# A change to a kernel

A Trainium2 kernel in raw Bass. Each change is traced through the code before it is run; then its result is given, and at the end why.

## The inputs

The reference program's inputs, by name, type and shape:

~~~text
x: float32 [6250, 128]
src: int32 [200000]
dst: int32 [200000]
edge_type_2: int32 [200000]
edge_type_64: int32 [200000]
edge_weight: float32 [200000]
L0_gnn_W_self: float32 [128, 128]
L0_gnn_b_self: float32 [128]
L0_gnn_W_msg: float32 [128, 128]
L0_gnn_b_msg: float32 [128]
L0_gnn_rel_emb: float32 [64, 128]
L1_gnn_W0: float32 [128, 128]
L1_gnn_b0: float32 [128]
L1_gnn_W1: float32 [128, 128]
L1_gnn_b1: float32 [128]
L1_gnn_attention: float32 [2, 4, 32]
L1_gnn_scale: float32 [2, 4, 32]
L1_gnn_offset: float32 [2, 4, 32]
L2_gnn_W_data: float32 [128, 128]
L2_gnn_b_data: float32 [128]
L2_gnn_W_control: float32 [128, 128]
L2_gnn_b_control: float32 [128]
L2_gnn_W_self: float32 [128, 128]
L2_gnn_b_self: float32 [128]
L3_gnn_W: float32 [128, 128]
L3_gnn_b: float32 [128]
~~~

## The kernel

This version passes the check below. Parts that the changes do not touch are left out, as marked.

~~~python
import concourse.bass as bass
from concourse import mybir
from contextlib import ExitStack
from collections import namedtuple
P = 128
ALU = mybir.AluOpType
ACT = mybir.ActivationFunctionType
AX = mybir.AxisListType
F32 = mybir.dt.float32
F32R = mybir.dt.float32r
BF16 = mybir.dt.bfloat16
I32 = mybir.dt.int32
# ... lines 13 to 15 left out
QUAD = 4
# ... lines 17 to 24 left out
NTE = 50
# ... lines 26 to 28 left out
def gnn_four_layers_kernel(nc, t, out):
# ... lines 30 to 34 left out
    NT = -(-N // P)
# ... lines 36 to 52 left out
    with ExitStack() as ctx:
        def sb(name, shape, dt, c=ctx):
            return c.enter_context(nc.sbuf_tensor(name, shape, dt))
        def sem(name, c=ctx):
            return c.enter_context(nc.semaphore(name))
        def ps(name, shape, c, dt=F32):
            return c.enter_context(nc.psum_tensor(name, shape, dt))
# ... lines 60 to 81 left out
        ident_f = sb("ident_f", [P, P], F32)
# ... lines 83 to 88 left out
        B = sb("B", [P, NT, P], F32)
        terms_at = nc.sbuf_base
        SUMS_BYTES = -(-NT * XW * 4 // 32) * 32
        ROW = 2 * P + 2
        terms = sb("terms", [P, (SUMS_BYTES + NT * ROW * 4) // 2], BF16)
        X = terms[:, 0:NT * 3 * P].rearrange("p (t s d) -> p t s d", s=3, d=P)
# ... lines 95 to 105 left out
        with ExitStack() as c1:
# ... lines 107 to 109 left out
            iota_1 = sb("iota_1", [P, 16], BF16, c1)
            tri_b = sb("tri_b", [P, P], BF16, c1)
            ones_b = sb("ones_b", [P, P], BF16, c1)
            ones_f = sb("ones_f", [P, P], F32, c1)
            zero_b = sb("zero_b", [P, P], BF16, c1)
            beyond = sb("beyond", [P, TOP * NX], BF16, c1)
            shut = sb("shut", [P, 1], F32, c1)
            second = sb("second", [P, 2, DIG // 2, 7, DIG, 2], BF16, c1)
            V = sb("V", [P, 3, 32 * 10, 2], BF16, c1)
            O = sb("O", [P, 2, 512], BF16, c1)
            R = sb("R", [P, 2, 512], BF16, c1)
            M = sb("M", [P, 512], BF16, c1)
            rank = sb("rank", [P, 2, 32], F32, c1)
            place = sb("place", [P, 2, 32, 2], BF16, c1)
            VO = sb("VO", [P, 2, 32 * 8 * DIG], BF16, c1)
            PM = sb("PM", [P, 2, 32, P], BF16, c1)
            ety64 = PM[:, :, :, :].rearrange("p h n w -> p (h n w)")[:, 0:2 * COLS].bitcast(I32)
            out_hot = sb("out_hot", [P, 2, 16, NTE + P + 2], BF16, c1)
            dego = sb("dego", [NT, P], F32, c1)
            degs = sb("degs", [P, NT], F32, c1)
            valid = sb("valid", [P, 2], F32, c1)
            total_of = sb("total_of", [P, 1], F32, c1)
            junk = out_hot[:, :, :, :].rearrange("p h n w -> p (h n w)")
            WT = sb("WT0", [P, 2, P], F32, c1)
            wnat = sb("wnat0", [P, 3, P], F32, c1)
            relT = sb("relT0", [P, REL], F32, c1)
            bias = sb("bias0", [P, 2, P], F32, c1)
            rel_r = sb("rel_r0", [REL, P], F32, c1)
            xT = sb("xT0", [P, P], F32, c1)
            msg = sb("msg0", [P, P], F32, c1)
            pR = [ps(f"pR{i}", [P, 512], c1) for i in range(2)]
            pV = [ps(f"pV{i}", [P, 512], c1) for i in range(2)]
            pD = ps("pD", [P, 512], c1)
            pL = ps("pL", [P, 3, P], c1)
# ... lines 144 to 153 stand in the diff
                if level == 2 and d == ND1 - 1:
                    w = 4
                if level == 3:
                    for j in range(min(TOP, NT - TOP * d)):
                        if j * NT // (2 * DIG) == part:
                            w, extra = 16, (TOP * d + j, j * NT // DIG % 2, j * NT % DIG)
                npos, ngrp, nf = ((8, 4, 8), (DIG, 2, 7), (DIG, 2, 6))[level - 1]
                return Unit(level, d, part, npos, ngrp, nf, w, extra)
            units = [unit_of(1, 0, n) for n in range(COLS // 32)]
            A_N = len(units)
            ready = {}
            for d in range(ND1 + 1):
                if d < ND1:
                    units += [unit_of(2, d, r) for r in range(DIG // 2)]
                    ready[d] = len(units)
                if d > 0:
                    units += [unit_of(3, d - 1, r) for r in range(DIG // 2 if d < ND1 else 2)]
# ... lines 171 to 177 stand in the diff
                i, sub = divmod(n - LIN_AT, 3)
                return (i, sub) if 0 <= i < NT else (None, None)
            def fields_of(n):
                u = units[n]
                held = u.nf + (2 if u.level == 1 else 1)
                return V[:, n % 3, 0:u.npos * u.ngrp * held, :].rearrange("p (f c) b -> p f c b", f=held)
            with nc.Block() as block:
# ... lines 185 to 188 left out
                def load_edges(eng, tl, name, done):
                    for a, b in by_sixteens(full):
                        eng.dma_start(tl[a:b, 0:COLS], t[name][a * COLS:b * COLS].rearrange("(p c) -> p c", c=COLS)).then_inc(done, 16)
                    if rest:
                        eng.dma_start(tl[full:full + 1, 0:rest], t[name][full * COLS:E].rearrange("(p c) -> p c", p=1)).then_inc(done, 16)
                @block.sync
                def _(sp):
                    sp.wait_ge(pads, 5)
                    for tl, name, done in ((esrc, "src", ends[0]), (edst, "dst", ends[1])):
                        load_edges(sp, tl, name, done)
# ... lines 199 to 201 left out
                    for j, w in enumerate(("L0_gnn_b_msg", "L0_gnn_b_self")):
                        sp.dma_start(bias[:, j, :], t[w].rearrange("(a n) -> a n", a=1).broadcast_to([P, P])).then_inc(s_load, 16)
                    sp.wait_ge(fields, FIELDS)
                    sp.wait_ge(prep, PREP)
                    sp.dma_start(edges_d.rearrange("(p c) f -> p (c f)", p=P), terms[:, 0:COLS * NF]).then_inc(s_stored, 16)
# ... lines 207 to 209 left out
                    for a, b in by_sixteens(last):
                        sp.dma_start(B[a:b, :, :], t["x"][a * NT:b * NT, :].rearrange("(p t) d -> p t d", t=NT)).then_inc(s_xin, 16)
                    sp.dma_start(B[last:P, 0:N - last * NT, :], t["x"][last * NT:N, :].rearrange("(p t) d -> p t d", p=P - last)).then_inc(s_xin, 16)
                @block.gpsimd
                def _(gp):
# ... lines 215 to 228 left out
                    gp.memset(ident_f[:, :], 0.0).then_inc(tri_made, 1)
                    gp.wait_ge(tri_made, 2)
                    gp.affine_select(out=ident_f[:, :], in_=ident_f[:, :], compare_op=ALU.not_equal, fill=1.0,
                                     base=0, pattern=[[-1, P]], channel_multiplier=1).then_inc(consts, 1)
                    gp.wait_ge(consts, 6)
                    gp.memset(B[96:P, N - (P - 1) * NT:NT, :], 0.0).then_inc(s_pad, 1)
                    gp.wait_ge(s_pad, 1)
                    gp.memset(ones_f[:, :], 1.0).then_inc(consts, 1)
# ... lines 237 to 242 left out
                    for d in range(ND1):
# ... lines 244 to 246 left out
                        gp.wait_ge(s_kind, 3 * d)
                        gp.tensor_scalar(high, kind, float(REL), -float(REL), ALU.is_ge, ALU.mult).then_inc(s_kind, 1)
                        gp.wait_ge(s_kind, 3 * d + 1)
                        gp.tensor_tensor(rel_p[:, a:b, :], twice(kind, b - a), twice(high, b - a), ALU.add).then_inc(s_kind, 1)
                        gp.wait_ge(s_kind, 3 * d + 2)
                        gp.tensor_scalar(kind, high, -1.0 / REL, None, ALU.mult).then_inc(s_kind, 1)
                    gp.wait_ge(s_kind, 3 * ND1)
                @block.scalar
                def _(act):
# ... lines 256 to 261 left out
                    act.activation(edges[:, :, F_SL], psrc, ACT.Copy, bias=1.0).then_inc(fields, 1)
                    act.activation(edges[:, :, F_TS], esrc, ACT.Copy).then_inc(fields, 1)
                    act.wait_ge(prep, 6)
                    act.activation(edges[:, :, F_DL], pdst, ACT.Copy, bias=1.0).then_inc(fields, 1)
                    act.activation(edges[:, :, F_TD], edst, ACT.Copy).then_inc(fields, 1)
                    act.wait_ge(prep, 11)
                    act.activation(edges[:, :, F_D1], psrc, ACT.Copy, bias=1.0).then_inc(fields, 1)
                    act.activation(edges[:, :, F_D2], pdst, ACT.Copy, bias=1.0).then_inc(fields, 1)
                    act.activation(edges[:, :, F_D3], edst, ACT.Copy, bias=1.0).then_inc(fields, 1)
                    def double(n):
                        u = units[n]
                        cols = u.npos * u.ngrp
                        if n >= 3:
                            act.wait_ge(s_val, n - 2)
                            act.wait_ge(s_outhot, 2 * min(n - 2, A_N))
                        if u.level == 1:
                            act.activation(fields_of(n), edges[:, u.part * 32:(u.part + 1) * 32, 0:10].rearrange("p c f -> p f c").unsqueeze(3).broadcast_to([P, 10, 32, 2]), ACT.Copy).then_inc(s_dup, 1)
                        elif u.level == 2:
                            act.wait_ge(s_ev, A_N)
                            held = first[:, u.d, :, :].rearrange("p f (a g) -> p (f a) g", g=DIG)[:, :, 2 * u.part:2 * u.part + 2]
                            act.activation(V[:, n % 3, 0:cols * 8, :].rearrange("p (a g) b -> p a g b", g=2), held.unsqueeze(3).broadcast_to([P, 8 * DIG, 2, 2]), ACT.Copy).then_inc(s_dup, 1)
                        else:
                            act.wait_ge(s_ev, ready[u.d])
                            held = second[:, u.d % 2, u.part, :, :, :].rearrange("p f a g -> p (f a g)")
                            act.activation(V[:, n % 3, 0:cols * 7, :], twice(held, cols * 7), ACT.Copy).then_inc(s_dup, 1)
                    def looked(n):
# ... lines 288 to 292 left out
                        act.activation(R[:, n % 2, 0:k], pR[n % 2][:, 0:k], ACT.Copy).then_inc(s_look, 1)
                    def paired(n):
# ... lines 295 to 299 left out
                        act.activation(place[:, n % 2, 0:cols, :], twice(rank[:, n % 2, 0:cols], cols), ACT.Copy).then_inc(s_pair, 1)
                    def evict(n):
# ... lines 302 to 304 left out
                        if u.level == 1:
                            there = first[:, :, :, 4 * u.part:4 * u.part + 4]
                            act.activation(there, got[:, :, 0:ND1, :].rearrange("p g b f -> p b f g"), ACT.Copy).then_inc(s_ev, 1)
                        elif u.level == 2:
                            if u.d >= 2:
                                act.wait_ge(s_dup, done_with[u.d - 2])
                            for g in range(2):
                                there = second[:, u.d % 2, 0:u.w // 2, :, 2 * u.part + g, :]
                                ins = act.activation(there, got[:, g, :, :].rearrange("p (a b) f -> p a f b", b=2), ACT.Copy)
                            ins.then_inc(s_ev, 1)
                        else:
                            for g in range(2):
# ... lines 317 to 323 left out
                                for col, k, at in pieces:
                                    part = got[:, g, at:at + k, :]
                                    act.activation(recs_v[:, col:col + k, :, 0:2], part[:, :, 0:2].unsqueeze(3).broadcast_to([P, k, 2, 2]), ACT.Copy, bias=-1.0)
                                    ins = act.activation(recs_v[:, col:col + k, :, 2:4].rearrange("p c k x -> p c x k"), part[:, :, 2:6].rearrange("p c (x k) -> p c x k", k=2), ACT.Copy)
                            ins.then_inc(s_ev, 1)
                    def weights_turned():
                        act.wait_ge(turned, 3)
                        act.activation(WT[:, :, :].rearrange("p w n -> p (w n)"), pW[:, 0:2 * P], ACT.Copy).then_inc(wt_made, 1)
                        act.activation(relT[:, :], pW[:, 2 * P:2 * P + REL], ACT.Copy).then_inc(wt_made, 1)
                    act.wait_ge(prep, PREP)
                    act.wait_ge(fields, FIELDS)
                    for a, b in phases:
# ... lines 336 to 338 left out
                        for n in range(a, b):
                            paired(n)
                            if n > a:
                                evict(n - 1)
                            if n + 1 < b:
                                looked(n + 1)
                            i, sub = slot_of(n)
                            if sub == 1:
                                act.wait_ge(s_tp, i + 1)
# ... lines 348 to 353 stand in the diff
                                weights_turned()
                            if n == A_N + 20 + 14:
                                act.wait_ge(s_deg, 4)
                                act.activation(degs[:, :], degs[:, :], ACT.Sqrt).then_inc(s_deg, 1)
                        evict(b - 1)
                @block.tensor
                def _(pe):
                    def count(n):
# ... lines 362 to 367 left out
                        pe.matmul(pR[n % 2][:, 0:k], tri_b[:, :], O[:, n % 2, 0:k], start=True, stop=False, skip_group_check=True)
                        for j in range(u.npos - 1):
                            m = u.npos - 1 - j
                            mm = pe.matmul(pR[n % 2][:, (j + 1) * row:k].rearrange("p (m r) -> p m r", r=row), ones_b[:, :],
                                           O[:, n % 2, j * row:(j + 1) * row].unsqueeze(1).broadcast_to([P, m, row]), start=False, stop=m == 1, skip_group_check=True)
                        mm.then_inc(s_cnt, 1)
                    def route(n):
# ... lines 375 to 381 left out
                        for g in range(u.ngrp):
                            for j in range(u.npos):
                                col = j * u.ngrp + g
                                mm = pe.matmul(pV[n % 2][:, g * row:(g + 1) * row].rearrange("p (f b) -> p f b", f=u.nf), PM[:, n % 2, col, :], values[:, :, col, :],
                                               start=j == 0, stop=j == u.npos - 1, skip_group_check=True)
                        mm.then_inc(s_out, 1)
                    def sources(n):
                        for h in range(2):
                            pe.wait_ge(s_outhot, 2 * n + h + 1)
                            for k in range(16):
                                mm = pe.matmul(pD[0:NT, 0:P], out_hot[:, h, k, 0:NT], out_hot[:, h, k, NTE + 1:NTE + 1 + P], start=n + h + k == 0,
                                               stop=n == A_N - 1 and h == 1 and k == 15, skip_group_check=True)
                            mm.then_inc(s_outadd, 1)
                    pe.wait_ge(consts, 11)
                    for a, b in phases:
                        count(a)
                        for n in range(a, b):
                            if n + 1 < b:
                                count(n + 1)
                            if n == A_N - 10:
                                pe.wait_ge(s_load, 16 * 5)
                                for w in range(2):
                                    pe.transpose(pW[:, w * P:(w + 1) * P], wnat[:, w, :], ident_f[:, :]).then_inc(turned, 1)
                                pe.transpose(pW[:, 2 * P:2 * P + REL], wnat[0:REL, 2, :], ident_f[0:REL, 0:REL]).then_inc(turned, 1)
                            if n == A_N + 4:
                                pe.wait_ge(wt_made, 2)
                                pe.matmul(pW[0:REL, 0:P], relT[:, :], WT[:, 0, :], start=True, stop=True).then_inc(s_wt, 1)
                            i, sub = slot_of(n)
                            if sub == 0:
                                pe.wait_ge(s_xin, XIN)
                                pe.wait_ge(s_xt, i)
                                pe.transpose(pL[:, 0, :], B[:, i, :], ident_f[:, :]).then_inc(s_tp, 1)
                            if sub == 1:
# ... lines 415 to 422 stand in the diff
                                pe.transpose(pW[:, P:P + NT], dego[:, :], ident_f[0:NT, 0:NT]).then_inc(s_deg, 1)
                            route(n)
                            if n < A_N:
                                sources(n)
                    pe.wait_ge(s_valid, 2)
                    for k in range(2):
                        mm = pe.matmul(pD[:, 0:1], ones_f[:, :], valid[:, k:k + 1], start=k == 0, stop=k == 1)
                    mm.then_inc(s_total, 1)
                @block.vector
                def _(v):
# ... lines 433 to 453 left out
                    v.tensor_scalar(pdst, pdst, DIG_SHIFT, None, ALU.logical_shift_right).then_inc(s_link, 1)
                    v.wait_ge(s_link, 1)
# ... lines 456 to 458 left out
                    link(v.tensor_tensor(ew, ew, edges[:, :, F_W], ALU.subtract))
                    link(v.tensor_copy(edges[:, :, F_W + 1], ew))
                    v.tensor_tensor(edges[:, :, F_W + 2], ew, edges[:, :, F_W + 1], ALU.subtract).then_inc(prep, 1)
                    v.tensor_scalar(ety2, ety2, 0.0, float(REL), ALU.not_equal, ALU.mult).then_inc(s_link, 1)
                    v.tensor_scalar(ety64, ety64, 0.0, float(REL - 1), ALU.max, ALU.min).then_inc(s_link, 1)
                    v.wait_ge(s_link, 3)
# ... lines 465 to 467 left out
                    v.memset(relx[:, :, :], 0.0).then_inc(s_link, 1)
# ... lines 469 to 478 left out
                    def ranks(n):
# ... lines 480 to 484 left out
                        ins = v.tensor_reduce(rank[:, n % 2, 0:cols], M[:, 0:cols * u.w].rearrange("p (n a) -> p n a", a=u.w), AX.X, ALU.add)
# ... lines 486 to 491 left out
                        o = O[:, n % 2, 0:cols * u.w].rearrange("p (a g w) -> p a g w", g=2, w=u.w)[:, :, g, :]
                        r = rank[:, n % 2, 0:cols].rearrange("p (a g) -> p a g", g=2)[:, :, g]
                        v.wait_ge(s_more, mores[0] - 1)
                        v.scalar_tensor_tensor(out=o[:, :, DIG], in0=r, scalar=float(P), in1=o[:, :, b], op0=ALU.is_ge, op1=ALU.mult).then_inc(s_more, 1)
                        v.wait_ge(s_more, mores[0])
                        v.scalar_tensor_tensor(out=r, in0=o[:, :, DIG], scalar=-float(P), in1=r, op0=ALU.mult, op1=ALU.add).then_inc(s_rank, 1)
                        v.tensor_tensor(o[:, :, b], o[:, :, b], o[:, :, DIG], ALU.subtract).then_inc(s_more, 1)
# ... lines 499 to 531 stand in the diff
                            v.tensor_copy(dego[:, :], pD[0:NT, 0:P]).then_inc(s_deg, 1)
                        if n == A_N + 20 + 11:
                            v.wait_ge(s_deg, 2)
                            v.tensor_scalar(degs[:, :], pW[:, P:P + NT], 1.0, None, ALU.add).then_inc(s_deg, 2)
                        if n == A_N + 20 + 18:
                            v.wait_ge(s_deg, 5)
                            v.reciprocal(deg_out[:, :], degs[:, :]).then_inc(s_deg, 1)
                    def relations(n):
                        steps = (lambda: v.tensor_copy(relw[:, 0:P], pW[0:REL, 0:P]),
                                 lambda: v.tensor_copy(relx[0:REL, 0, :], pW[0:REL, 0:P]),
                                 lambda: v.tensor_tensor(rel_r[:, :], pW[0:REL, 0:P], relx[0:REL, 0, :], ALU.subtract),
                                 lambda: v.tensor_copy(relx[0:REL, 1, :], rel_r[:, :]),
                                 lambda: v.tensor_tensor(relx[0:REL, 2, :], rel_r[:, :], relx[0:REL, 1, :], ALU.subtract))
                        k = n - (A_N + 8)
                        if 0 <= k < len(steps):
                            if k == 0:
                                v.wait_ge(s_wt, 1)
                            v.wait_ge(s_link, 4 + k)
                            steps[k]().then_inc(s_link, 1)
                    def counted(k, a, b):
                        v.scalar_tensor_tensor(out=junk[:, 0:b - a], in0=recs_v[:, a:b, 1, 0], scalar=0.0, in1=one_b[:, 0:1].broadcast_to([P, b - a]),
                                               op0=ALU.is_ge, op1=ALU.mult, accum_out=valid[:, k:k + 1]).then_inc(s_valid, 1)
                    def sources(n):
                        for h in range(2):
                            if n >= 1:
                                v.wait_ge(s_outadd, 2 * n + h - 1)
# ... lines 558 to 560 left out
                            ins.then_inc(s_outhot, 1)
                    mores = [0]
                    for a, b in phases:
                        hot(a)
                        for n in range(a, b):
                            u = units[n]
                            cols = u.npos * u.ngrp
                            v.wait_ge(s_look, n + 1)
                            if n >= 1:
                                v.wait_ge(s_rank, n)
                            v.tensor_tensor(M[:, 0:cols * u.w], O[:, n % 2, 0:cols * u.w], R[:, n % 2, 0:cols * u.w], ALU.mult).then_inc(s_mul, 1)
# ... lines 572 to 578 stand in the diff
                                v.wait_ge(s_out, n - 1)
                            if u.extra is not None:
                                v.wait_ge(s_more, mores[0])
                            pairs = fields_of(n)[:, 0:u.nf, :, :]
                            where = O[:, n % 2, 0:cols * u.w].rearrange("p (n a b) -> p n a b", b=2, a=u.w // 2)
# ... lines 584 to 594 stand in the diff
                                v.wait_ge(s_ev, done_with[ND1 - 3])
                                counted(0, 0, (ND1 - 2) * TOP * NX)
                    v.wait_ge(s_ev, UN)
                    v.wait_ge(s_valid, 1)
                    counted(1, (ND1 - 2) * TOP * NX, RC)
                    v.wait_ge(s_total, 1)
                    v.tensor_scalar(total_of[:, :], pD[:, 0:1], float(SLOTS) - 0.5, None, ALU.is_lt).then_inc(s_total, 1)
                    v.wait_ge(s_total, 2)
                    v.tensor_scalar(shut[:, :], total_of[:, :], -4096.0, None, ALU.mult).then_inc(s_total, 1)
                    v.tensor_scalar(n_over[:, :], total_of[0:1, :], float(E), None, ALU.mult)
                    v.wait_ge(s_total, 3)
                    v.tensor_scalar(iota_own[:, :], iota_b[:, :], shut[:, 0:1], None, ALU.subtract)
        A = sb("A", [P, NT, XW], F32)
# ... lines 608 to 650 left out
        def aggregate_shared(mode, name, acc):
# ... lines 652 to 656 left out
            with ExitStack() as c:
# ... lines 658 to 661 left out
                pC = [ps(f"pC{name}{i}", [P, PAIR, wide], c) for i in range(2)]
                pO = [ps(f"pO{name}{i}", [P, PAIR, 2 * P], c) for i in range(2)]
# ... lines 664 to 672 left out
                with nc.Block() as block:
# ... lines 674 to 678 left out
                    def _(v):
# ... lines 680 to 735 left out
                        def add(o, j):
                            for par in range(2):
# ... lines 738 to 740 left out
                                for k in range(PAIR):
                                    v.wait_ge(s_acc, (g + 2) * PAIR + k)
                                    dst = acc[:, bass.ds(bs[k], 1), 0:width].rearrange("p a w -> p (a w)")
                                    ins = v.tensor_tensor(dst, dst, pO[par][:, k, 0:width], ALU.add)
                                    if mode == "typed":
# ... lines 746 to 748 left out
                                        ins = v.tensor_tensor(number, number, pC[par][:, k, 0:1], ALU.add)
# ... lines 750 to 771 left out
                    def _(act):
                        act.sem_inc(s_cs, DEPTH)
                        def evacuate(g, par):
                            act.wait_ge(s_c, g + 3)
                            act.wait_ge(s_o, g + 1)
                            act.activation(Cs[:, par, :, :], pC[par][:, :, :], ACT.Copy).then_inc(s_cs, 1)
# ... lines 778 to 795 left out
                    def _(pe):
                        pe.sem_inc(s_c, DEPTH)
                        pe.sem_inc(s_o, DEPTH)
                        def table(g, par):
# ... lines 800 to 803 left out
                            for k in range(PAIR):
                                if by_source:
                                    mm = pe.matmul(pC[par][:, k, 0:P], h1[:, par, k, 0:P], h2[:, par, k, :], start=True, stop=True)
                                    if mode == "relation":
                                        mm = pe.matmul(pC[par][:, k, P:2 * P], h3[:, par, k, :], h2[:, par, k, :], start=True, stop=True)
                                    else:
                                        mm = pe.matmul(pC[par][:, k, P:2 * P], h1[:, par, k, P:2 * P], h2[:, par, k, :], start=True, stop=True)
                                else:
                                    mm = pe.matmul(pC[par][:, k, :], h2[:, par, k, :], h1[:, par, k, :], start=True, stop=True)
                            mm.then_inc(s_c, 1)
                        count = pe.value_load(n_over[0:1, 0:1], min_val=0, max_val=MOST)
                        def block_of_chunks(o):
                            pe.wait_ge(s_codes, o * CONV + CONV)
                            apart(pe)
                            with pe.Fori(0, NJ) as j:
                                i = o * NJ + j
                                with pe.If(i * (2 * PAIR) < count):
                                    table(2 * i, 0)
                                    table(2 * i + 1, 1)
                                    for par in range(2):
# ... lines 824 to 827 left out
                                        for k in range(PAIR):
# ... lines 829 to 831 left out
                                            if mode == "weighted":
                                                mm = pe.matmul(o_k, Cs[:, par, k, :], A[:, bass.ds(As[k], 1), :].rearrange("p a w -> p (a w)"), start=True, stop=True)
                                            elif mode == "typed":
                                                for h in range(2):
                                                    for s in range(2):
                                                        mm = pe.matmul(pO[par][:, k, h * P:(h + 1) * P], Cs[:, par, k, h * P:(h + 1) * P],
                                                                       Xr[:, bass.ds(As[k], 1), s * P:(s + 1) * P].rearrange("p a w -> p (a w)"), start=(s == 0), stop=(s == 1))
                                                mm = pe.matmul(pC[par][:, k, 0:2], Cs[:, par, k, P:2 * P], Xr[:, 0, 2 * P:ROW], start=True, stop=True)
                                            elif mode == "plain":
                                                for s in range(2):
                                                    mm = pe.matmul(o_k, Cs[:, par, k, 0:P], Xr[:, bass.ds(As[k], 1), s * P:(s + 1) * P].rearrange("p a w -> p (a w)"),
                                                                   start=(s == 0), stop=(s == 1))
                                            else:
                                                for s in range(3):
                                                    mm = pe.matmul(o_k, Cs[:, par, k, 0:P], X[:, bass.ds(As[k], 1), s, :].rearrange("p a w -> p (a w)"),
                                                                   start=(s == 0), stop=(s == 2 and not by_source))
                                                if mode == "relation":
                                                    for s in range(3):
                                                        mm = pe.matmul(o_k, Cs[:, par, k, P:2 * P], relx[:, s, :], start=False, stop=(s == 2))
                                        mm.then_inc(s_o, 1)
# ... lines 852 to 857 left out
        def aggregate_own(mode, name, acc, k):
# ... lines 859 to 867 left out
            NHB = 4 if mode == "relation" else 2
            AHEAD = 3 if mode == "relation" else 2
            nW, nB, nV = len(WEIGHTS[k]), len(BIASES[k]), len(VECTORS[k])
            with ExitStack() as c:
# ... lines 872 to 901 left out
                WT = sb(f"nWT{name}", [P, nW, P], F32, c) if nW else None
# ... lines 903 to 912 left out
                xT = sb(f"nxT{name}", [P, QUAD, P], F32, c) if nW else None
                wnat = xT[:, 0:nW, :] if nW else None
# ... lines 915 to 921 left out
                pC = [ps(f"qC{name}{i}", [P, 8, P], c) for i in range(2)]
                if mode == "relation":
                    pO = [ps(f"qO{name}{i}", [P, 512], c) for i in range(2)]
                    pE = ps(f"qE{name}", [P, 512], c)
                elif mode == "typed":
                    pO = [ps(f"qO{name}{i}", [P, 512], c) for i in range(2)]
                    pA = ps(f"qA{name}", [P, 2 * P], c)
                else:
                    pO = [ps(f"qO{name}{i}", [P, 512], c) for i in range(2)]
                pN = ps(f"qN{name}", [P, QUAD, P], c)
# ... lines 932 to 937 left out
                SUMS = len(pO)
                s_rel, s_relt, s_reln, s_relm = [sem(f"{n}{name}", c) if mode == "relation" else None for n in ("t_rel", "t_relt", "t_reln", "t_relm")]
                s_total = sem(f"t_total{name}", c) if mode != "weighted" else None
# ... lines 941 to 952 left out
                s_bare, s_wt = [sem(f"{n}{name}", c) if k == 2 else None for n in ("t_bare", "t_wt")]
# ... lines 954 to 980 left out
                with nc.Block() as block:
                    @block.sync
                    def _(sp):
# ... lines 984 to 1005 left out
                        if k == 4:
# ... lines 1007 to 1009 left out
                            for m in range(NB):
                                lo, hi = m * G7, (m + 1) * G7
                                sp.wait_ge(s_new, m + 1)
                                for a, b in by_sixteens(last):
                                    sp.dma_start(out[a * NT:b * NT, :].rearrange("(p t) d -> p t d", t=NT)[:, lo:hi, :], B[a:b, lo:hi, :]).then_inc(s_out, 16)
# ... lines 1015 to 1037 left out
                    def _(v):
# ... lines 1039 to 1047 left out
                        def make(i, q):
# ... lines 1049 to 1058 left out
                            if mode == "weighted":
# ... lines 1060 to 1065 left out
                                ins = v.tensor_tensor(h1[:, par, 0:n, :, :].rearrange("p n s (a b) -> p n s a b", b=2),
# ... lines 1067 to 1096 left out
                        def take(i):
# ... lines 1098 to 1101 left out
                            else:
# ... lines 1103 to 1112 left out
                                ins = v.tensor_tensor(dst, dst, total[:, 0, :], ALU.add)
                                if mode == "typed":
                                    ins = v.tensor_tensor(A1[:, tile_of(i), 0:P], A1[:, tile_of(i), 0:P], total[:, 1, :], ALU.add)
# ... lines 1116 to 1157 left out
                        def node(m, tl, q):
                            n = [DONE[tl, q]]
                            def step(ins):
# ... lines 1161 to 1293 left out
                            if k == 3:
# ... lines 1295 to 1302 left out
                                if at == (0, 5):
                                    after()
                                    for j in range(G7):
                                        ins = v.scalar_tensor_tensor(out=sqr[:, j, :], in0=vec[:, 1, :], scalar=A1[:, m * G7 + j, P:P + 1], in1=sqr[:, j, :],
# ... lines 1307 to 1389 left out
                    def _(act):
# ... lines 1391 to 1481 left out
                        def batch(o, m):
                            for tl, i in turns(o):
                                for u in range(U):
                                    n = cut[u + 1] - cut[u]
                                    if mode == "typed":
                                        G = i * U + u
# ... lines 1488 to 1523 left out
                    def _(pe):
                        pe.sem_inc(s_c, PRE)
                        pe.sem_inc(s_o, PRE)
                        def table(i, u):
                            G = i * U + u
# ... lines 1529 to 1531 left out
                            for j in range(cut[q + 1] - cut[q]):
                                if mode == "weighted":
                                    for s in range(3):
                                        mm = pe.matmul(pC[u % 2][:, j, :], bare[G % 3][:, j, 0, :], h1[:, q % NHB, j, s, :], start=s == 0, stop=s == 2)
# ... lines 1536 to 1538 left out
                                mm = pe.matmul(pC[u % 2][:, j, :], lhsT, rhs, start=True, stop=True)
                            mm.then_inc(s_c, 1)
                        def weights():
                            if nW:
# ... lines 1543 to 1545 left out
                                for j in range(nW):
                                    mm = pe.transpose(pN[:, j, :], wnat[:, j, :], ident_f[:, :])
                                mm.then_inc(s_written, 1)
                        def node(m, tl, q):
                            def turn(use, hf, source=None):
                                lo, hi = HALVES[hf]
                                pe.wait_ge(s_read, pn(m, use))
                                for j in range(lo, hi):
                                    mm = pe.transpose(pN[:, j - lo, :], W1[:, j, :] if source is None else source[:, m * G7 + j, 0:P], ident_f[:, :])
                                mm.then_inc(s_written, 1)
                            def project(use, hf, w, row=None):
# ... lines 1557 to 1561 left out
                                for j in range(hi - lo):
                                    mm = pe.matmul(pN[:, j, :], xT[:, j, :], WT[:, w, :], start=row is None, stop=row is None or j == hi - lo - 1, skip_group_check=True)
# ... lines 1564 to 1597 left out
                        def batch(o, m):
                            for tl, i in turns(o):
                                for u in range(U):
# ... lines 1601 to 1617 left out
                                    if mode == "typed":
                                        if q > 0:
                                            mm = whole(i, q)
# ... lines 1621 to 1623 left out
                                    for j in range(n):
# ... lines 1625 to 1632 left out
                                        if mode == "relation":
                                            mm = pe.matmul(pO[i % SUMS][:, 0:width], table_j, x, start=False, stop=last, skip_group_check=True)
                                        else:
                                            mm = pe.matmul(pO[i % SUMS][:, 0:width], table_j, x, start=first, stop=last)
                                    if mode == "typed" and q == 0:
                                        if i > 0:
                                            pe.wait_ge(s_halved, i)
                                        mm = whole(i, q)
# ... lines 1641 to 1645 left out
                        def whole(i, q):
                            pe.wait_ge(s_kept, i * NQ + q + 1)
                            for a in range(cut[q], cut[q + 1]):
                                mm = pe.matmul(pA[:, :], kept_r[:, q % 2, a - cut[q], :], Xr[:, a, 0:2 * P], start=a == 0, stop=a == NT - 1)
# ... lines 1650 to 1739 left out
~~~

## The check

Each version is built for the chip and then run in the instruction-level simulator with its race detector on. The run must end, and the outputs must be finite and agree with the reference within bounds. A version can fail by a data race, a semaphore race, a deadlock, NaN or inf, wrong values, a read of memory that it has not written, or a refusal by the build. The simulator fills memory that was never written with NaN and refuses most reads of bytes that still belong to an earlier tile.

## Change 1, to the kernel above

~~~diff
--- before.py
+++ after.py
@@ -144,10 +144,10 @@
             pW = ps("pW", [P, 512], c1)
             names = ("loads", "pads", "consts", "tri_made", "prep", "fields", "s_pad0", "s_load0", "s_xin0", "s_stored", "turned", "wt_made",
                      "s_dup", "s_hot", "s_cnt", "s_look", "s_mul", "s_rank", "s_more", "s_pair", "s_val", "s_perm", "s_out", "s_ev",
-                     "s_outhot", "s_outadd", "s_deg", "s_tp0", "s_xt0", "s_y0", "s_lin0", "s_link0", "s_wt0", "s_valid", "s_total", "s_kind")
+                     "s_outhot", "s_outadd", "s_deg", "s_tp0", "s_xt0", "s_y0", "s_lin0", "s_round0", "s_link0", "s_wt0", "s_valid", "s_total", "s_kind")
             (loads, pads, consts, tri_made, prep, fields, s_pad, s_load, s_xin, s_stored, turned, wt_made,
              s_dup, s_hot, s_cnt, s_look, s_mul, s_rank, s_more, s_pair, s_val, s_perm, s_out, s_ev,
-             s_outhot, s_outadd, s_deg, s_tp, s_xt, s_y, s_lin, s_link, s_wt, s_valid, s_total, s_kind) = [sem(n, c1) for n in names]
+             s_outhot, s_outadd, s_deg, s_tp, s_xt, s_y, s_lin, s_round, s_link, s_wt, s_valid, s_total, s_kind) = [sem(n, c1) for n in names]
             ends = [sem(f"ends{i}", c1) for i in range(2)]
             def unit_of(level, d, part):
                 w, extra = DIG, None
@@ -171,7 +171,7 @@
             UN = len(units)
             phases = [(0, A_N), (A_N, UN)]
             done_with = {u.d: n + 1 for n, u in enumerate(units) if u.level == 3}
-            LIN, LIN_AT = 7, A_N + 28
+            LIN, ROUND, LIN_AT = 3, 2, A_N + 28
             assert LIN_AT + 3 * NT + 1 <= UN
             PREP, FIELDS = 16, 7
             def slot_of(n):
@@ -348,6 +348,15 @@
                                 if i >= 1:
                                     act.wait_ge(s_y, i)
                                 act.activation(xT[:, :], pL[:, 0, :], ACT.Copy).then_inc(s_xt, 1)
+                            if sub == 2:
+                                act.wait_ge(s_y, i + 1)
+                                if i == 0:
+                                    act.wait_ge(s_stored, 16)
+                                act.activation(X[:, i, 0, :], pL[:, 1, :], ACT.Copy).then_inc(s_round, 1)
+                            if sub == 0 and i >= 1 or n == LIN_AT + 3 * NT:
+                                done = (n - LIN_AT) // 3 - 1
+                                act.wait_ge(s_lin, done * LIN + 2)
+                                act.activation(X[:, done, 1, :], msg[:, :], ACT.Copy).then_inc(s_round, 1)
                             if n + 2 < b:
                                 double(n + 2)
                             if n == A_N - 8:
@@ -415,8 +424,9 @@
                                 pe.wait_ge(s_xt, i + 1)
                                 if i >= 1:
                                     pe.wait_ge(s_lin, (i - 1) * LIN + 2)
+                                pe.matmul(pL[:, 1:3, :], ones_f[0:1, :], bias[0:1, :, :], start=True, stop=False, skip_group_check=True)
                                 for w in range(2):
-                                    mm = pe.matmul(pL[:, 1 + w, :], xT[:, :], WT[:, w, :], start=True, stop=True)
+                                    mm = pe.matmul(pL[:, 1 + w, :], xT[:, :], WT[:, w, :], start=False, stop=w == 1, skip_group_check=True)
                                 mm.then_inc(s_y, 1)
                             if n == A_N + 20 + 8:
                                 pe.wait_ge(s_deg, 1)
@@ -499,33 +509,18 @@
                         mores[0] += 1
                     def linear(n, step):
                         i, sub = slot_of(n)
-                        after_last = sub == 0 and i >= 1 or (n == LIN_AT + 3 * NT)
-                        if step == 0 and after_last:
-                            i = (n - LIN_AT) // 3 - 1
-                            v.wait_ge(s_lin, i * LIN + 6)
-                            v.tensor_tensor(X[:, i, 2, :], msg[:, :], X[:, i, 1, :], ALU.subtract).then_inc(s_lin, 1)
-                            return
-                        if sub != 2:
-                            return
-                        own_x = B[:, i, :]
-                        if step == 0:
+                        if sub == 0 and i >= 1 or n == LIN_AT + 3 * NT:
+                            done = (n - LIN_AT) // 3 - 1
+                            if step == 0:
+                                v.wait_ge(s_round, done * ROUND + 1)
+                                v.wait_ge(s_lin, done * LIN + 1)
+                                v.tensor_tensor(msg[:, :], pL[:, 1, :], X[:, done, 0, :], ALU.subtract).then_inc(s_lin, 1)
+                            if step == 3:
+                                v.wait_ge(s_round, done * ROUND + 2)
+                                v.tensor_tensor(X[:, done, 2, :], msg[:, :], X[:, done, 1, :], ALU.subtract).then_inc(s_lin, 1)
+                        if sub == 2 and step == 2:
                             v.wait_ge(s_y, i + 1)
-                            if i >= 1:
-                                v.wait_ge(s_lin, i * LIN)
-                            v.tensor_tensor(msg[:, :], pL[:, 1, :], bias[:, 0, :], ALU.add).then_inc(s_lin, 1)
-                            v.tensor_tensor(own_x, own_x, pL[:, 2, :], ALU.add).then_inc(s_lin, 1)
-                        if step == 1:
-                            if i == 0:
-                                v.wait_ge(s_stored, 16)
-                            v.wait_ge(s_lin, i * LIN + 2)
-                            v.tensor_scalar(X[:, i, 0, :], msg[:, :], 1.0, None, ALU.mult).then_inc(s_lin, 1)
-                        if step == 2:
-                            v.wait_ge(s_lin, i * LIN + 3)
-                            v.tensor_tensor(msg[:, :], msg[:, :], X[:, i, 0, :], ALU.subtract).then_inc(s_lin, 1)
-                            v.tensor_tensor(own_x, own_x, bias[:, 1, :], ALU.add).then_inc(s_lin, 1)
-                        if step == 3:
-                            v.wait_ge(s_lin, i * LIN + 5)
-                            v.tensor_scalar(X[:, i, 1, :], msg[:, :], 1.0, None, ALU.mult).then_inc(s_lin, 1)
+                            v.tensor_tensor(B[:, i, :], B[:, i, :], pL[:, 2, :], ALU.add).then_inc(s_lin, 1)
                     def degrees(n):
                         if n == A_N + 20 + 4:
                             v.wait_ge(s_outadd, 2 * A_N)
@@ -572,7 +567,6 @@
                             linear(n, 0)
                             if n + 1 < b:
                                 hot(n + 1)
-                            linear(n, 1)
                             ranks(n)
                             linear(n, 2)
                             if n >= 2:
@@ -584,11 +578,11 @@
                             v.tensor_tensor(VO[:, n % 2, 0:cols * u.nf * u.w].rearrange("p (f n a b) -> p f n a b", b=2, a=u.w // 2, f=u.nf),
                                             where.unsqueeze(1).broadcast_to([P, u.nf, cols, u.w // 2, 2]),
                                             pairs.unsqueeze(3).broadcast_to([P, u.nf, cols, u.w // 2, 2]), ALU.mult).then_inc(s_val, 1)
-                            linear(n, 3)
                             degrees(n)
                             relations(n)
                             v.wait_ge(s_pair, n + 1)
                             equal(v, PM[:, n % 2, 0:cols, :], place[:, n % 2, 0:cols, :], cols, P).then_inc(s_perm, 1)
+                            linear(n, 3)
                             if n < A_N:
                                 sources(n)
                             if n == done_with[ND1 - 3] + 3:
~~~

### Trace

1. Hunks in order.
   - Names: adds semaphore `s_round`.
   - Constants: `LIN` goes from 7 to 3 and `ROUND = 2` is new. `LIN_AT` stays.
   - Scalar: at `sub == 2`, writes `X[:, i, 0, :]` from `pL[:, 1, :]`. At the following `sub == 0` (or the tail), writes `X[:, done, 1, :]` from `msg`. Both increment `s_round`.
   - Tensor: a one-row matmul puts `bias` into `pL[:, 1:3, :]` with start=True, and the two weight matmuls become start=False.
   - Vector `linear`: three instructions per tile, namely the B add, the first subtract and the second subtract.
   - Vector loop: the call `linear(n, 1)` goes, and `linear(n, 3)` moves after the PM write.

2. Counts. The name list and the tuple gain `s_round` at the same position, so nothing shifts. For tile 0 (slots L, L+1, L+2, then L+3), the B add at L+2 makes `s_lin` 1. The subtract at L+3 step 0 makes it 2, and step 3 makes it 3. ACT makes `s_round` 1 at L+2 and 2 at L+3. Tile 1 gives `s_lin` 4, 5, 6 and `s_round` 3, 4. The last tile finishes at `n == LIN_AT + 3 * NT`, which the assert keeps inside the units. There `slot_of` gives (None, None), and `sub == 0 and i >= 1` stops at the first test. Each semaphore has one incrementing engine, and the values agree with `done * LIN + 1`, `done * LIN + 2`, `done * ROUND + 1` and `done * ROUND + 2`.

3. Is the bias matmul legal and fed? `ones_f[0:1, :]` is [1, 128] and `bias[0:1, :, :]` is [1, 2, 128]. Both are F32 at partition 0. The output is 256 columns of F32, inside the 1536 bytes of `pL`, which is one bank. `ones_f` is set under `consts`, and PE opens with `pe.wait_ge(consts, 11)`. `bias` comes by DMA on `s_load`, and PE waits `16 * 5` at A_N - 10. Two bias loads are printed and three `wnat` planes are used, which makes 5. Lines 199 to 201 are left out, but the old vector use of `bias` had no printed wait of its own beyond this chain.

4. Does accumulation give W x + b? The start=True matmul clears the bank's bits and sets those of columns 128 to 383. The two start=False matmuls find the bits set and add. The Trainium skill's PSUM page says start clears bits, not data, so `pL[:, 0, :]` keeps its bytes, and `pe.wait_ge(s_xt, i + 1)` shows it was already read. No other matmul into this bank comes between the three. `stop` only on the last, with `skip_group_check=True`, is the form of `project`. The next tile's transpose may clear the bits, but only after the group has ended. The values match the old bias additions up to fp32 rounding order.

5. Does PE overwrite `pL[:, 1:3, :]` too early? For tile 1 PE waits `s_lin` >= 2. That value follows the vector B add (1) and the first subtract (2). The subtract itself waited `s_round` >= 1, so the ACT read is finished too. All three reads are covered.

6. The transpose into `pL[:, 0, :]` for tile i shares the bank, and its own waits are only `s_xin` and `s_xt`. Could it meet the subtract that now runs at the same slot n? Vector issues `linear(n, 0)` before `hot(n + 1)`. PE issues `count(n + 1)` before the transpose, and `count` reads `O`, which `hot` writes. The wait line in `count` is among 362 to 367, left out, but `s_hot` must carry that dependence. VectorE is strict FIFO, and the subtract precedes the instruction that signals. The ACT read precedes the subtract through `s_round`, and the B add precedes `s_perm` of the slot before. The transpose is therefore behind every reader.

7. ACT and Vector at slot `sub == 2`: ACT reads `pL[:, 1, :]` after `s_y` >= i + 1, and Vector reads `pL[:, 2, :]` after the same value. Does anything order them? `paired(n)` only follows `ranks(n)`, after which Vector goes straight to `linear(n, 2)`. No semaphore separates the two reads. The PSUM page states that reads against reads of one bank and quadrant by two engines can collide on the chip. The columns are disjoint and neither is a write, so there is no data dependence. Whether the check's detector counts two reads as a bank conflict is not shown by any printed line. This stays open as the main risk.

8. `msg` lifetime. The first subtract writes it. ACT reads it after `s_lin` >= done*3 + 2, and the second subtract reads it after `s_round` >= done*2 + 2. That also covers its read of `X[:, done, 1, :]`. The next tile's write waits `s_round` >= 2*done + 3 and `s_lin` >= 3*done + 4, which are past both readers.

9. Removed waits. `s_stored` moved from Vector to ACT at i == 0, before the first write into X. Vector's first X write follows `s_round` >= 2, so it inherits that wait. The alias with `terms` is safe from the outgoing DMA. `B[:, i, :]` is rewritten after `s_y`, which follows its transpose. The removed `s_lin` waits guarded msg-to-X chains that now cross engines through the new waits.

10. Deadlock. At slot L+3 Vector step 0 needs ACT's slot L+2 copy. ACT places it after `looked(L+3)`, and it needs only `s_y` from PE slot L+1 and, for tile 0, `s_stored`. ACT at L+3 then needs `s_lin` 2, which Vector gives before `ranks`. Vector step 3 needs ACT past `evict(L+2)` and `looked(L+4)`. These need `route(L+2)` (previous `s_perm`) and `count(L+4)` (`hot(L+4)`, issued earlier in this slot). `linear(n, 3)` stands after `s_perm` for n, so PE is not held either. The tail slot closes the same way.

11. Operands. The subtract takes one PSUM input and one bf16 SBUF input, and ACT reads fp32 PSUM and writes bf16 SBUF. Both are allowed. No buffer grows.

12. Weighing: counts, lifetimes and progress all close. The riskiest new access is the ACT read of `pL[:, 1, :]`, closed against PE by `pe.wait_ge(s_lin, (i - 1) * LIN + 2)` through Vector's wait on `s_round`. Only the unordered pair of reads in step 7 remains, and it changes no bytes by data dependence. The forecast is a pass, with a data race report as the alternative.

Verdict before the run: it passes the check (chance of passing: 72 in 100).

### Result

The version failed with a data race.

~~~text
PsumBankConflict: PSUM bank conflict (core 0): Activation READ(pL) and the earlier DVE READ(pL) both use PSUM bank 5, partitions 0-31, and nothing orders them: the earlier instruction is DVE instruction #644 and engine Activation is only synchronized with DVE instructions through #643.
Prior Instruction I-17801 : DVE TensorTensor wait:S[s_y0]>=1 out=[dt.float32@B_set:[[6272, 128], [1, 128]]] in=[dt.float32@B_set:[[6272, 128], [1, 128]], dt.float32@pL_set+256:[[384, 128], [1, 128]]] op=AluOpType.add  update:S[s_lin0]++1
Current Instruction I-1201 : ACT Activation wait:S[s_stored]>=16 out=[dt.bfloat16@terms_set:[[38228, 128], [1, 128]]] in=[dt.float32@pL_set+128:[[384, 128], [1, 128]], 0, 1, 0] func=ActivationFunctionType.Copy  update:S[s_round0]++1
~~~

## Trying a fix

Step 7 found this: DVE #644, the B add on `s_y0` >= 1, and the Activation copy both read `pL`, bank 5. Activation knows DVE through #643 only. Its copy must wait for `s_lin` >= `i * LIN + 1`, the add's own increment, which also carries `s_y`.

~~~diff
--- before.py
+++ after.py
@@ -350,5 +350,5 @@
                                 act.activation(xT[:, :], pL[:, 0, :], ACT.Copy).then_inc(s_xt, 1)
                             if sub == 2:
-                                act.wait_ge(s_y, i + 1)
+                                act.wait_ge(s_lin, i * LIN + 1)
                                 if i == 0:
                                     act.wait_ge(s_stored, 16)
~~~

The B add makes `s_lin` 3i + 1, so the copy now follows that read and, through it, the matmuls. The next increment waits for `s_round` and cannot overtake the wait. Vector reaches the add after `ranks(n)` and needs only `s_y` there, so no cycle forms. The later subtract already waits for `s_round`. What remains is the next transpose's ordering through the left-out wait in `count`, and any hidden fault in accumulation; a pass is likely. Chance of passing: 87 in 100.

The patched version passed the check.

The pass confirms that the added order ends the report and that no deadlock or wrong value follows in the simulator; the patched version was not run on a chip. It cures the fault. The change stays whole, but the copy of `pL[:, 1, :]` can no longer overlap the B add. A `s_round` wait before the B add would order the pair the other way round.

## Why change 1 failed

The PSUM page of the Trainium skill gives the rule: any two engines on one bank and quadrant at once collide, reads against reads and disjoint columns included. Before the change DVE alone read planes 1 and 2, and ACT's read of plane 0 ended before `s_y`.

On a chip (not run) overlapping reads would raise `PSUM_COLLISION` and mostly return wrong data.

The trace in hindsight. Step 7 had the pair, the missing order and the rule, yet left the case open: "Whether the check's detector counts two reads as a bank conflict is not shown by any printed line." The check fails on a data race, and under the rule this unordered pair can collide, so step 7 had grounds to forecast a failure.

Step 12 compounded this: "it changes no bytes by data dependence" is the wrong test for a bank collision, since the PSUM page says colliding readers mostly get wrong data. Step 12 named the right access, the ACT read of `pL[:, 1, :]`, but rested on its being "closed against PE", though the danger was DVE. The evidence was printed: one `s_y` wait on each engine, and no wait of either for the other's read. The patched version replaces the one on ACT. The counts in steps 2, 5 and 8 hold on recounting.

To carry over. When a change moves one reader of a PSUM tensor to another engine, list every access by the other engines to that bank in the same 32-partition quadrants and require an order through semaphores, direct or by a chain, for each pair, two reads of disjoint columns included. Two waits on the same producer semaphore order both readers after the producer, not against each other.
